# A change to a kernel

A Trainium2 kernel in raw Bass. Each change is traced through the code before it is run; then its result is given, and at the end why.

## The inputs

From the reference program:

~~~python
kernel_name = 'mk_xattn_ffn_d2_seqx_r8_c8d6c7'
~~~

The reference program's inputs, by name, type and shape:

~~~text
x: float32 [8, 256, 128]
ctx_1024: float32 [8, 64, 128]
mask_Bx1x1xS2_ik0: int32 [8, 1, 1, 64]
mask_1x1xSxS2_ik0: int32 [1, 1, 256, 64]
L0_xattn_Wq: float32 [128, 128]
L0_xattn_Wk: float32 [128, 128]
L0_xattn_Wv: float32 [128, 128]
L0_xattn_Wp: float32 [128, 128]
L0_xattn_bp: float32 [128]
L0_ffn_Wg: float32 [128, 16]
L0_ffn_bg: float32 [16]
L0_ffn_bias: float32 [16]
L0_ffn_W1: float32 [16, 128, 256]
L0_ffn_b1: float32 [16, 256]
L0_ffn_W2: float32 [16, 256, 128]
L0_ffn_b2: float32 [16, 128]
L1_xattn_Wq: float32 [128, 128]
L1_xattn_bq: float32 [128]
L1_xattn_Wk: float32 [128, 128]
L1_xattn_bk: float32 [128]
L1_xattn_Wv: float32 [128, 128]
L1_xattn_bv: float32 [128]
L1_ffn_Wg: float32 [128, 8]
L1_ffn_W1: float32 [8, 128, 512]
L1_ffn_b1: float32 [8, 512]
L1_ffn_W2: float32 [8, 512, 128]
L1_ffn_b2: float32 [8, 128]
~~~

## The kernel

This version passes the check below. Parts that the changes do not touch are left out, as marked.

~~~python
from contextlib import ExitStack
import concourse.bass as bass
from concourse import mybir
ALU = mybir.AluOpType
ACT = mybir.ActivationFunctionType
AX = mybir.AxisListType
F32 = mybir.dt.float32
BF16 = mybir.dt.bfloat16
I32 = mybir.dt.int32
U32 = mybir.dt.uint32
P = 128
B, S, D = 8, 256, 128
S2 = 64
H, DH = 16, 8
TOK = B * S
NT = TOK // P
QT = S // P
NC = H // 2
SCALE = DH ** -0.5
EPS = 1e-5
Q_PART = [0, 0, 0, 1, 1, 2]
K_PART = [0, 1, 2, 0, 1, 0]
NP = len(Q_PART)
KR = NP * 2 * DH
MASK = 2.0 ** 100
E0N, F0 = 16, 256
UP0 = TOK
REG0 = 2 * TOK + P
PAD0 = E0N * REG0
U = 8
NB0 = 2 * TOK // P + E0N
E1N, F1, CAP = 8, 512, 256
UP1 = 2 * CAP
REG1 = 3 * CAP
ROW = D + 1
# ... lines 36 to 38 left out
def tensors(nc, ctx):
    m = Named()
    def sb(name, shape, dt=F32):
        return ctx.enter_context(nc.sbuf_tensor(name, shape, dt))
    m.ident = sb("ident", [P, P])
    m.identb = sb("identb", [P, P], BF16)
# ... lines 45 to 51 stand in the diff
    m.ids = sb("ids", [P, NT, 2], I32)
    m.side = sb("side", [P, 3, QT, 2])
    m.padrow = sb("padrow", [P, 2 * ROW])
    m.grid = sb("grid", [1, NB0, E0N])
    m.wq, m.wk, m.wv = ([sb(f"{w}{L}", [P, P]) for L in (0, 1)] for w in ("wq", "wk", "wv"))
# ... lines 57 to 70 stand in the diff
    m.b1_0 = sb("b1_0", [P, E0N * F0])
    m.b2_0 = sb("b2_0", [P, E0N * D])
    m.b1_1 = sb("b1_1", [P, E1N, 4])
    m.x = sb("x", [P, NT, D])
    m.ctxr = sb("ctxr", [P, 4, P])
    m.ctxT = sb("ctxT", [P, 512])
# ... lines 77 to 80 left out
    m.mi = sb("mi", [P, 2, S2], I32)
    m.mf = sb("mf", [P, 2, S2])
    m.pi = sb("pi", [S2, B], I32)
    m.pf = sb("pf", [S2, B])
    m.subT = sb("subT", [S2, S])
    m.live = sb("live", [P, B, S], BF16)
    m.mb = sb("mb", [S2, B, S], BF16)
# ... lines 88 to 109 left out
    m.attT = sb("attT", [P, 2, S])
    m.xl = sb("xl", [P, 2, 2, QT, ROW])
    m.xlT = sb("xlT", [P, 2, S])
    m.lg = sb("lg", [P, NT, E0N])
# ... lines 114 to 147 left out
    m.w1_1 = m.w1_0[:, :].rearrange("p (e f) -> p e f", e=E1N)
    m.w2_1 = m.w2_0[:, :, :].rearrange("p g (e d) -> p (g e d)", e=E0N).rearrange("p (e g d) -> p e g d", e=E1N, g=4)
    m.b2_1 = m.b2_0[:, 0:E1N * D]
    m.yl = m.hT[:, 0, :].rearrange("p (n k t d) -> p n k t d", n=2, k=2, t=QT)
    m.zero = m.hT[:, 0, :]
    m.keep = m.hT[0:S2, 1, :].bitcast(BF16).rearrange("p (b q) -> p b q", b=B)
    m.kf = m.xbT[:, :, :].rearrange("p n q -> p (n q)")
    m.kr = m.hb[:, :, :].rearrange("p n q -> p (n q)")
    m.self32 = m.pT[0:80, 0:4, :].rearrange("p c q -> p (c q)")
    m.ctxD = m.pT[:, 4:8, :].rearrange("p c q -> p (c q)").rearrange("p (b k) -> p b k", b=B)
# ... lines 158 to 160 left out
def mixture_kernel(nc, a, out):
    with ExitStack() as ctx:
        m = tensors(nc, ctx)
        xs0 = nc.dram_tensor("xs0", [PAD0 + P, ROW], F32).ap()
        xs1 = nc.dram_tensor("xs1", [E1N * REG1, ROW], F32).ap()
# ... lines 166 to 182 stand in the diff
        sem.k_split = ctx.enter_context(nc.semaphore("k_split"))
        sem.krep_in = ctx.enter_context(nc.semaphore("krep_in"))
        sem.kst_ok = ctx.enter_context(nc.semaphore("kst_ok"))
        sem.v_ps = ctx.enter_context(nc.semaphore("v_ps"))
        sem.v_ok = ctx.enter_context(nc.semaphore("v_ok"))
        sem.sub_ps = ctx.enter_context(nc.semaphore("sub_ps"))
        sem.keep_ok = ctx.enter_context(nc.semaphore("keep_ok"))
        sem.live_ps = ctx.enter_context(nc.semaphore("live_ps"))
        sem.live_ok = ctx.enter_context(nc.semaphore("live_ok"))
        sem.var1 = ctx.enter_context(nc.semaphore("var1"))
        sem.guess1 = ctx.enter_context(nc.semaphore("guess1"))
        sem.xn_ok = ctx.enter_context(nc.semaphore("xn_ok"))
        sem.xn_ps = ctx.enter_context(nc.semaphore("xn_ps"))
        sem.xnT_ok = ctx.enter_context(nc.semaphore("xnT_ok"))
        sem.q_ps = ctx.enter_context(nc.semaphore("q_ps"))
        sem.qf_ok = ctx.enter_context(nc.semaphore("qf_ok"))
        sem.qh_ok = ctx.enter_context(nc.semaphore("qh_ok"))
        sem.qr_ok = ctx.enter_context(nc.semaphore("qr_ok"))
        sem.qm_ok = ctx.enter_context(nc.semaphore("qm_ok"))
        sem.ql_ok = ctx.enter_context(nc.semaphore("ql_ok"))
        sem.a_ps = ctx.enter_context(nc.semaphore("a_ps"))
        sem.mx_ok = ctx.enter_context(nc.semaphore("mx_ok"))
        sem.mx_ps = ctx.enter_context(nc.semaphore("mx_ps"))
        sem.rm_ok = ctx.enter_context(nc.semaphore("rm_ok"))
        sem.t_ps = ctx.enter_context(nc.semaphore("t_ps"))
        sem.pT_ok = ctx.enter_context(nc.semaphore("pT_ok"))
        sem.o_ps = ctx.enter_context(nc.semaphore("o_ps"))
        sem.oT_ok = ctx.enter_context(nc.semaphore("oT_ok"))
        sem.on_ps = ctx.enter_context(nc.semaphore("on_ps"))
        sem.att_ok = ctx.enter_context(nc.semaphore("att_ok"))
        sem.at_ps = ctx.enter_context(nc.semaphore("at_ps"))
        sem.attT_ok = ctx.enter_context(nc.semaphore("attT_ok"))
        sem.pj_ps = ctx.enter_context(nc.semaphore("pj_ps"))
        sem.x1_ok = ctx.enter_context(nc.semaphore("x1_ok"))
        sem.var2 = ctx.enter_context(nc.semaphore("var2"))
        sem.guess2 = ctx.enter_context(nc.semaphore("guess2"))
        sem.xl_ok = ctx.enter_context(nc.semaphore("xl_ok"))
        sem.xl2_ok = ctx.enter_context(nc.semaphore("xl2_ok"))
        sem.xl_ps = ctx.enter_context(nc.semaphore("xl_ps"))
        sem.xlT_ok = ctx.enter_context(nc.semaphore("xlT_ok"))
        sem.lg_ps = ctx.enter_context(nc.semaphore("lg_ps"))
        sem.lg_ok = ctx.enter_context(nc.semaphore("lg_ok"))
        sem.oh_ok = ctx.enter_context(nc.semaphore("oh_ok"))
        sem.rank_ps = ctx.enter_context(nc.semaphore("rank_ps"))
        sem.slot_ok = ctx.enter_context(nc.semaphore("slot_ok"))
        sem.cnt_ps = ctx.enter_context(nc.semaphore("cnt_ps"))
        sem.gate_d = ctx.enter_context(nc.semaphore("gate_d"))
        sem.gate_e = ctx.enter_context(nc.semaphore("gate_e"))
        sem.gate_ok = ctx.enter_context(nc.semaphore("gate_ok"))
        sem.table_ok = ctx.enter_context(nc.semaphore("table_ok"))
        sem.pad_ok = ctx.enter_context(nc.semaphore("pad_ok"))
        sem.padded = ctx.enter_context(nc.semaphore("padded"))
        sem.mbc_ok = ctx.enter_context(nc.semaphore("mbc_ok"))
        sem.bx_ps = ctx.enter_context(nc.semaphore("bx_ps"))
        sem.bxT_ok = ctx.enter_context(nc.semaphore("bxT_ok"))
        sem.place_ok = ctx.enter_context(nc.semaphore("place_ok"))
        sem.bh_ps = ctx.enter_context(nc.semaphore("bh_ps"))
        sem.bh_ok = ctx.enter_context(nc.semaphore("bh_ok"))
        sem.bt_ps = ctx.enter_context(nc.semaphore("bt_ps"))
        sem.bhT_ok = ctx.enter_context(nc.semaphore("bhT_ok"))
        sem.by_ps = ctx.enter_context(nc.semaphore("by_ps"))
        sem.by_ok = ctx.enter_context(nc.semaphore("by_ok"))
        sem.ex_ps = ctx.enter_context(nc.semaphore("ex_ps"))
        sem.exT_ok = ctx.enter_context(nc.semaphore("exT_ok"))
        sem.eh_ps = ctx.enter_context(nc.semaphore("eh_ps"))
        sem.ehT_ok = ctx.enter_context(nc.semaphore("ehT_ok"))
        sem.ey_ps = ctx.enter_context(nc.semaphore("ey_ps"))
        sem.ey_ok = ctx.enter_context(nc.semaphore("ey_ok"))
        sem.eb_in = ctx.enter_context(nc.semaphore("eb_in"))
        sem.xo_ok = ctx.enter_context(nc.semaphore("xo_ok"))
# ... lines 253 to 258 stand in the diff
        wq, wk, wv, vb = m.wq, m.wk, m.wv, m.vb
        EN = [E0N, E1N]
# ... lines 261 to 264 left out
        def eight(engine, table, j, top):
# ... lines 266 to 273 stand in the diff
        def store(sp, b):
            sp.wait_ge(sem.xo_ok, b + 1)
            sp.dma_start(out.rearrange("b s d -> (b s) d")[b * S:(b + 1) * S, :].rearrange("(t p) d -> p t d", p=P),
# ... lines 277 to 323 stand in the diff
                if n >= 2:
                    sp.wait_ge(sem.t_ps, 4 * (n - 1))
                for i, part in enumerate(Q_PART):
                    sp.wait_ge(ready[part], n + 1)
                    sp.dma_start(m.qst[16 * i:16 * i + 16, n % 2, :, :], src[part][:, n % 2, :]).then_inc(qst_in[n % 2], 16)
            def back_rows(L, b):
                n = B * L + b
                if b == 0:
                    for done in back[L]:
                        sp.wait_ge(done, 16 * (NB0 if L == 0 else 2 * E1N) // len(back[L]))
                if n >= 2:
                    sp.wait_ge(sem.mbc_ok, n - 1)
                for k in range(2):
# ... lines 337 to 343 stand in the diff
                sp.dma_start(xs0[bass.ds(r, P), :], m.padrow[:, 0:ROW]).then_inc(sem.padded, 16)
# ... lines 345 to 347 left out
            sp.wait_ge(sem.padded, 16 * E0N)
            sp.wait_ge(sem.filled, 16 * (1 + E1N + 4))
            def load_block(j, u, wait):
# ... lines 351 to 355 left out
                sp.dma_start(m.xb[:, u, :], xs0[bass.ds(r, P), :]).then_inc(xb_in[u], 16)
            row = []
# ... lines 358 to 372 stand in the diff
            for e in range(E1N):
# ... lines 374 to 376 left out
                for h in range(2):
                    sp.dma_start(m.xb[:, 2 * (e % 4) + h, :], xs1[bass.ds(r + h * P, P), :]).then_inc(xb_in[e % 4], 16)
# ... lines 379 to 383 left out
            sp.wait_ge(sem.stored, 16 * B)
# ... lines 385 to 420 stand in the diff
                if L == 0 and b >= 2:
# ... lines 422 to 426 left out
                for t in range(QT):
                    i = pe.transpose(PM[:, t * P:(t + 1) * P], m.xn[:, n % 2, t, :], m.ident[:])
# ... lines 429 to 434 stand in the diff
                if L == 0 and b >= 2:
                    pe.wait_ge(sem.x1_ok, b - 1)
                mm(PJ[:, 0:S], wq[L][:], m.xnT[:, n % 2, :]).then_inc(sem.q_ps, 1)
            def scores(L, b, u):
                n, t, g = B * L + b, u // 2, u % 2
                if u == 0:
                    pe.wait_ge(sem.kst_ok, L + 1)
                    pe.wait_ge(qst_in[n % 2], 16 * NP * (n // 2 + 1))
# ... lines 443 to 490 left out
            def att_transpose(L, b):
# ... lines 492 to 495 left out
                for t in range(QT):
# ... lines 497 to 508 stand in the diff
                pe.wait_ge(sem.xl_ok, n + 1)
# ... lines 510 to 515 left out
            def router(L, b):
                n = B * L + b
                pe.wait_ge(sem.xlT_ok, n + 1)
# ... lines 519 to 528 stand in the diff
                pe.wait_ge(sem.oh_ok, n + 1)
                o = [PG[:, 64 + t * w:64 + (t + 1) * w] for t in range(QT)]
# ... lines 531 to 534 left out
                mm(o[1], m.onesb[:], m.s1[:, n % 2, :, 0:EN[L]], start=False, stop=True, skip_group_check=True).then_inc(sem.rank_ps, 1)
            def counts(L):
                pe.wait_ge(sem.slot_ok, B * (L + 1))
                mm(PG[:, 0:2 * EN[L]], m.onesb[:], m.s2[:, (B - 1) % 3, :, 0:EN[L]]).then_inc(sem.cnt_ps, 1)
            def order(L):
                o = [(scores, 0, 0), (scores, 0, 1)]
                if L == 0:
                    o += [(att_transpose, -1)]
                o += [(scores, 0, 2)]
                if L == 0:
                    o += [(project, -1)]
                o += [(scores, 0, 3), (xn_transpose, 1), (q_product, 1), (max_transpose, 0), (scores_T, 0, 0),
# ... lines 547 to 553 stand in the diff
                if first <= 0:
                    wait(pe, sem.bxT_ok, s - 1)
                    pe.wait_ge(xb_in[u], (s - u) * (16 // U) + 16)
                    pe.transpose(bank(0, 0)[:, 0:P], m.xb[:, u, 0:D], m.ident[:]).then_inc(sem.bx_ps, 1)
# ... lines 558 to 592 left out
            def expert_h(e):
                pe.wait_ge(sem.exT_ok, e + 1)
                for g in range(4):
                    if 4 * e + g >= 4:
                        pe.wait_ge(sem.ehT_ok, 4 * e + g - 3)
                    mm(m.ps[g][:, 0:S], m.w1_1[:, e, g * P:(g + 1) * P], m.xbT[:, e % 2, :]).then_inc(sem.eh_ps, 1)
            def expert_y(e):
# ... lines 600 to 603 left out
                for t in range(2):
                    for g in range(4):
                        i = mm(o[:, t * P:(t + 1) * P], m.hT[:, e % 2, g * S + t * P:g * S + (t + 1) * P], m.w2_1[:, e, g, :],
# ... lines 607 to 613 stand in the diff
                    expert_h(e)
                if e + 1 < E1N:
# ... lines 616 to 619 left out
        def _(dve):
            done = [0]
            def then(i):
                done[0] += 1
                i.then_inc(sem.v_step, 1)
# ... lines 625 to 647 stand in the diff
                    dve.wait_ge(sem.t_ps, 4 * B)
# ... lines 649 to 688 stand in the diff
                    i = dve.bn_stats(st[:, n % 2, t, :], m.x[:, 2 * b + t, :])
# ... lines 690 to 693 left out
                ts(ve[:, n % 2, :], mv[:, n % 2, :, 1], EPS, None, ALU.add).then_inc(ready, 1)
# ... lines 695 to 701 left out
            def combine(L, b):
                n = B * L + b
                dve.wait_ge(yl_in[n % 2], 32 * (n // 2 + 1))
                for k in range(2):
                    for t in range(QT):
                        x = m.x[:, 2 * b + t, :]
                        i = stt(x, m.yl[:, n % 2, k, t, :], m.wt[:, k, 2 * b + t:2 * b + t + 1], x, ALU.mult, ALU.add)
                    if k == 0:
                        then(i)
# ... lines 711 to 720 stand in the diff
                root(0, n, sem.guess1)
# ... lines 722 to 725 left out
                i.then_inc(sem.xn_ok, 1)
# ... lines 727 to 730 left out
            def q_rest(L, b):
                n = B * L + b
                dve.wait_ge(sem.qh_ok, n + 1)
                src = m.qf[:, n % 2, :] if L else PJ[:, 0:S]
# ... lines 735 to 748 left out
            def normalise(L, b):
# ... lines 750 to 755 left out
                tt(m.att[:, n % 2, :, :, :], o[:, :, 0:16].rearrange("p g (h d) -> p g h d", h=2),
                   m.rec[:, n % 2, :, :].unsqueeze(3).broadcast_to([P, 16, 2, DH]), ALU.mult).then_inc(sem.att_ok, 1)
            def residual(L, b):
                n = B * L + b
# ... lines 760 to 765 stand in the diff
                    add = m.att[:, n % 2, :, :, :].rearrange("p (t c) h d -> p t (c h d)", t=QT)
                tt(x, x, add, ALU.add).then_inc(sem.x1_ok, 1)
                dve.wait_ge(sem.x1_ok, n + 1)
                statistics(1, n, b, sem.var2)
            def normal2(L, b):
# ... lines 771 to 778 left out
                for t in range(QT):
                    i = ts(m.xl[:, n % 2, 0, t, 0:D], m.x[:, 2 * b + t, :], m.mv[:, 1, n % 2, t, 0:1], m.rs[:, 1, n % 2, t:t + 1],
                           ALU.subtract, ALU.mult)
                i.then_inc(sem.xl_ok, 1)
# ... lines 783 to 789 stand in the diff
                for t in range(2 * b, 2 * b + 2):
                    i = dve.max_index(m.i8[:, t, :], m.v8[:, t, :], m.lg[:, t, 0:E])
# ... lines 792 to 796 left out
                tt(m.s2[:, b % 3, :, 0:E], m.s1[:, n % 2, :, 0:E], m.oh[:, n % 2, 1, :, 0:E], ALU.add).then_inc(sem.oh_ok, 1)
            def places(L, b):
                n, E = B * L + b, EN[L]
# ... lines 800 to 808 left out
                dst = m.slot[:, 2 * b:2 * b + 2, :]
# ... lines 810 to 834 left out
            def table(L):
                dve.wait_ge(sem.cnt_ps, L + 1)
                E = EN[L]
# ... lines 838 to 864 left out
                ts(m.blk_e[:, 0:NB0], m.be[:], float(E0N - 1), None, ALU.min).then_inc(sem.table_ok, 1)
            def order(L):
                o = [(maximum, 0, 0), (maximum, 0, 1), (normal1, 1), (maximum, 0, 2), (residual, -1), (maximum, 0, 3)]
# ... lines 868 to 874 stand in the diff
            keys(1)
            def block_step(s, u, first=1, last=3):
                if last >= 1 and first <= 1:
# ... lines 878 to 881 left out
                    dve.tensor_copy(m.place[:, s - 1:s], m.xb[:, (u - 1) % U, D:ROW].bitcast(I32)).then_inc(sem.place_ok, 1)
                    dve.wait_ge(sem.bh_ps, s)
                    wait(dve, sem.bt_ps, s - 2)
                    dve.tensor_tensor(m.hb[:, (u - 1) % 2, :], m.ps[2 + (u - 1) % 2][:, 0:F0],
                                      m.b1_0[:, bass.ds(e * F0, F0)], ALU.add).then_inc(sem.bh_ok, 1)
                if last >= 3:
                    e = expert[s - 3]
                    v = (u - 3) % U
                    dve.wait_ge(sem.by_ps, s - 2)
# ... lines 891 to 897 stand in the diff
                block_step(s, s % U, first=max(0, s - NB0 + 1), last=s)
# ... lines 899 to 905 stand in the diff
                    dve.wait_ge(back[1][e % 4], 32 * (e // 4))
                for t in range(2):
                    i = tt(m.yb[:, 2 * (e % 4) + t, :], [PJ, PG][e % 2][:, t * P:(t + 1) * P], m.b2_1[:, e * D:(e + 1) * D], ALU.add)
# ... lines 909 to 913 left out
        def _(act):
            fn = act.activation
            def copy(o, i):
                return fn(o, i, ACT.Copy)
# ... lines 918 to 962 left out
            def attT(L, b):
# ... lines 964 to 966 left out
            def xlT(L, b):
# ... lines 968 to 970 left out
                copy(m.xlT[:, n % 2, :], PM[:, 0:S]).then_inc(sem.xlT_ok, 1)
            def order(L):
                o = [(attT, -1)] if L == 0 else []
                return o + [(xnT, 1), (guess2, -1), (q_high, 1), (maxima, 0), (q_middle, 1), (weights, 0, 0), (weights, 0, 1),
                            (xlT, -1), (weights, 0, 2), (weights, 0, 3), (guess1, 2), (sums, 0)]
            def gates(L):
                act.wait_ge(sem.gate_d, L + 1)
                if L == 1:
# ... lines 979 to 985 stand in the diff
                if first <= 0:
# ... lines 987 to 989 left out
                if last >= 2 and first <= 2:
                    act.wait_ge(sem.bt_ps, s - 1)
                    wait(act, sem.by_ps, s - 3)
                    act.activation(m.hT[:, u % 2, 0:F0], m.ps[4 + u % 2][:, 0:F0], ACT.Relu).then_inc(sem.bhT_ok, 1)
# ... lines 994 to 1002 left out
            for e in range(E1N):
                for g in range(4):
# ... lines 1005 to 1007 left out
                    fn(m.hT[:, e % 2, g * S:(g + 1) * S], m.ps[g][:, 0:S], ACT.Gelu_apprx_tanh,
                       bias=m.b1_1[:, e, g:g + 1]).then_inc(sem.ehT_ok, 1)
# ... lines 1010 to 1012 left out
        def _(pool):
            def send(L):
# ... lines 1015 to 1020 stand in the diff
                                     m.ids[:, 2 * b:2 * b + 2, :].rearrange("p t k -> p k t")).then_inc(sem.g_step, 1)
# ... lines 1022 to 1027 left out
                                                    oob_is_err=False).then_inc(sent[L][n % 2], 16)
            last_place = pool.to_reg(2 * TOK - 1)
# ... lines 1030 to 1036 stand in the diff
                pool.wait_ge(sem.by_ok, j + 1)
                return_rows(0, m.yb[:, u, :], m.place[:, j:j + 1], back[0][u])
            pool.wait_ge(sem.filled, 16 * (1 + E1N + 4))
# ... lines 1040 to 1048 left out
def constants():
    import numpy as np
    sel = np.zeros((80, NC, 2, S2), np.float32)
# ... lines 1052 to 1056 left out
    hmask = np.zeros((KR, 2), np.float32)
    for r in range(KR):
        hmask[r, r % 16 // DH] = 1.0
    ids = (p[:, None, None] + P * np.arange(NT)[None, :, None] + TOK * np.arange(2)[None, None, :]).astype(np.int32)
    side = np.zeros((P, 3, QT, 2), np.float32)
# ... lines 1062 to 1066 left out
    return {"c_ident": np.eye(P, dtype=np.float32), "c_upper": np.triu(np.ones((P, P), np.float32), 1),
            "c_sel": sel.reshape(80, NC * P), "c_hmask": hmask,
            "c_iota": np.tile(np.arange(E0N, dtype=np.float32), (P, 1)), "c_ids": ids, "c_side": side,
            "c_pad": pad.reshape(P, 2 * ROW),
            "c_grid": np.tile(np.arange(NB0, dtype=np.float32)[:, None], (1, 1, E0N)).reshape(1, NB0, E0N)}
# ... lines 1072 to 1076 left out
    data = {n: np.asarray(inputs[n]) for n in _DATA}
    for w in ("Wq", "Wk", "Wv"):
        data[f"L1_xattn_{w}"] = data[f"L1_xattn_{w}"].T
    for L in (0, 1):
# ... lines 1081 to 1094 left out
~~~

## The check

Each version is built for the chip and then run in the instruction-level simulator with its race detector on. The run must end, and the outputs must be finite and agree with the reference within bounds. A version can fail by a data race, a semaphore race, a deadlock, NaN or inf, wrong values, a read of memory that it has not written, or a refusal by the build. The simulator fills memory that was never written with NaN and refuses most reads of bytes that still belong to an earlier tile.

## Change 1, to the kernel above

~~~diff
--- before.py
+++ after.py
@@ -45,7 +45,6 @@
     m.upper = sb("upper", [P, P], BF16)
     m.upperf = sb("upperf", [P, P])
     m.onesb = sb("onesb", [P, P], BF16)
-    m.ones1 = sb("ones1", [1, P])
     m.sel = sb("sel", [80, NC, P], BF16)
     m.hmask = sb("hmask", [KR, 2])
     m.iota_e = sb("iota_e", [P, E0N])
@@ -57,14 +56,13 @@
     m.vb = [sb(f"vb{L}", [P, B, NC, 32]) for L in (0, 1)]
     m.kst = sb("kst", [KR, B, NC, 2, S2], BF16)
     m.wp = sb("wp", [P, P])
-    m.bp = sb("bp", [1, P])
+    m.bp = sb("bp", [P, P])
     m.bq = sb("bq", [P, 1])
     m.bk = sb("bk", [P, 1])
-    m.bv = sb("bv", [1, P])
+    m.bv = sb("bv", [P, P])
     m.wg0 = sb("wg0", [P, E0N])
-    m.bg0 = sb("bg0", [1, E0N])
-    m.bias0 = sb("bias0", [1, E0N])
-    m.bgs = sb("bgs", [1, E0N])
+    m.bg0 = sb("bg0", [P, 2, E0N])
+    m.bgs = sb("bgs", [P, E0N])
     m.wg1 = sb("wg1", [P, E1N])
     m.w1_0 = sb("w1_0", [P, E0N * F0])
     m.w2_0 = sb("w2_0", [P, 2, E0N * D])
@@ -166,17 +164,25 @@
         ys = [nc.dram_tensor(f"ys{L}", [2 * TOK, D], F32).ap() for L in (0, 1)]
         PA, PT_, PO, PM, PJ, PG = m.ps[0:2], m.ps[2:4], m.ps[4], m.ps[5], m.ps[6], m.ps[7]
         sem = Named()
+        sem.in_q = ctx.enter_context(nc.semaphore("in_q"))
+        sem.in_l1 = ctx.enter_context(nc.semaphore("in_l1"))
+        sem.in_small = ctx.enter_context(nc.semaphore("in_small"))
+        sem.zero_ok = ctx.enter_context(nc.semaphore("zero_ok"))
+        sem.vb_ok = ctx.enter_context(nc.semaphore("vb_ok"))
+        sem.sub_ok = ctx.enter_context(nc.semaphore("sub_ok"))
+        sem.xp_ok = ctx.enter_context(nc.semaphore("xp_ok"))
+        sem.mb_ok = ctx.enter_context(nc.semaphore("mb_ok"))
+        sem.v0_ok = ctx.enter_context(nc.semaphore("v0_ok"))
+        sem.mb0_ok = ctx.enter_context(nc.semaphore("mb0_ok"))
         sem.in_const = ctx.enter_context(nc.semaphore("in_const"))
         sem.in_ctx = ctx.enter_context(nc.semaphore("in_ctx"))
         sem.in_mask = ctx.enter_context(nc.semaphore("in_mask"))
         sem.in_ffn = ctx.enter_context(nc.semaphore("in_ffn"))
         sem.in_w1 = ctx.enter_context(nc.semaphore("in_w1"))
-        sem.in_x = ctx.enter_context(nc.semaphore("in_x"))
         sem.filled = ctx.enter_context(nc.semaphore("filled"))
         sem.v_step = ctx.enter_context(nc.semaphore("v_step"))
         sem.a_step = ctx.enter_context(nc.semaphore("a_step"))
         sem.g_step = ctx.enter_context(nc.semaphore("g_step"))
-        sem.const_ok = ctx.enter_context(nc.semaphore("const_ok"))
         sem.ctx_ps = ctx.enter_context(nc.semaphore("ctx_ps"))
         sem.ctx_ok = ctx.enter_context(nc.semaphore("ctx_ok"))
         sem.k_ps = ctx.enter_context(nc.semaphore("k_ps"))
@@ -253,6 +259,7 @@
         sem.stored = ctx.enter_context(nc.semaphore("stored"))
         def sems(name, n):
             return [ctx.enter_context(nc.semaphore(f"{name}{i}")) for i in range(n)]
+        in_x = sems("in_x", 4)
         qst_in, yl_in, xb_in = sems("qst_in", 2), sems("yl_in", 2), sems("xb_in", U)
         sent = [sems("sent_a", 2), sems("sent_b", 2)]
         back = [sems("back_a", U), sems("back_b", 4)]
@@ -266,8 +273,8 @@
             return nc.values_load_multi_w_load_instructions(
                 table[0:1, j:j + 8], engines=[engine], min_val=0, max_val=top,
                 skip_runtime_bounds_check_because="table() bounds them")[1]
-        def steps(L, order):
-            for i in range(-2, B + 1):
+        def steps(L, order, first=-2, end=B + 1):
+            for i in range(first, end):
                 for stage, lead, *more in order:
                     if 0 <= i + lead < B:
                         stage(L, i + lead, *more)
@@ -277,47 +284,43 @@
                          m.x[:, 2 * b:2 * b + 2, :]).then_inc(sem.stored, 16)
         @block.sync
         def _(sp):
-            consts = [(m.ident[:], a["c_ident"]), (m.upperf[:], a["c_upper"]), (m.self32[:], a["c_sel"]),
-                      (m.hmask[:], a["c_hmask"]), (m.iota_e[:], a["c_iota"]), (m.ids[:], a["c_ids"]),
-                      (m.side[:], a["c_side"]), (m.padrow[:], a["c_pad"]), (m.grid[:], a["c_grid"])]
-            sp.dma_start(m.ctxr[:], a["ctx_1024"].rearrange("b k d -> (b k) d").rearrange("(t p) d -> p t d", p=P)).then_inc(sem.in_ctx, 16)
-            for dst, src in consts:
-                sp.dma_start(dst, src).then_inc(sem.in_const, 16)
-            for L, n in ((0, "L0_xattn_"), (1, "L1_xattn_")):
-                for w, k in ((wq, "Wq"), (wk, "Wk"), (wv, "Wv")):
-                    sp.dma_start(w[L][:], a[n + k]).then_inc(sem.in_ctx, 16)
-            sp.dma_start(m.bk[:], a["L1_xattn_bk"]).then_inc(sem.in_ctx, 16)
-            sp.dma_start(m.bq[:], a["L1_xattn_bq"]).then_inc(sem.in_ctx, 16)
-            sp.dma_start(m.bv[:], a["L1_xattn_bv"].rearrange("(o d) -> o d", o=1)).then_inc(sem.in_ctx, 16)
-            sp.dma_start(m.x[:], a["x"].rearrange("b s d -> (b s) d").rearrange("(t p) d -> p t d", p=P)).then_inc(sem.in_x, 16)
-            sp.dma_start(m.mi[:], a["mask_1x1xSxS2_ik0"].rearrange("a b q k -> (a b q) k").rearrange("(t p) k -> p t k", p=P)).then_inc(sem.in_mask, 16)
-            sp.dma_start(m.pi[:], a["mask_Bx1x1xS2_ik0"]).then_inc(sem.in_mask, 16)
-            row = lambda n: a[n].rearrange("(o d) -> o d", o=1)
-            for dst, src in ((m.wp[:], a["L0_xattn_Wp"]), (m.bp[:], row("L0_xattn_bp")), (m.wg0[:], a["L0_ffn_Wg"]),
-                             (m.bg0[:], row("L0_ffn_bg")), (m.bias0[:], row("L0_ffn_bias")), (m.wg1[:], a["L1_ffn_Wg"]),
-                             (m.w1_0[:].rearrange("p (e f) -> p e f", e=E0N), a["L0_ffn_W1"].rearrange("e d f -> d e f")),
-                             (m.w2_0[:, 0].rearrange("p (e d) -> p e d", e=E0N), a["L0_ffn_W2"][:, 0:P, :].rearrange("e f d -> f e d")),
-                             (m.w2_0[:, 1].rearrange("p (e d) -> p e d", e=E0N), a["L0_ffn_W2"][:, P:2 * P, :].rearrange("e f d -> f e d")),
-                             (m.b1_0[:], a["L0_ffn_b1"].rearrange("e f -> (e f)").partition_broadcast(P)),
-                             (m.b2_0[:], a["L0_ffn_b2"].rearrange("e d -> (e d)").partition_broadcast(P)),
-                             (m.b1_1[:], a["c_b1T"])):
-                sp.dma_start(dst, src).then_inc(sem.in_ffn, 16)
-            sp.wait_ge(sem.in_const, 16 * len(consts))
-            sp.dma_start(xs0[PAD0:PAD0 + P, :], m.padrow[:, 0:ROW]).then_inc(sem.filled, 16)
-            for e in range(E1N):
-                sp.dma_start(xs1[e * REG1 + CAP:e * REG1 + 2 * CAP, :].rearrange("(p r) d -> p (r d)", r=2),
+            for dst, src in ((m.ident[:], a["c_ident"]),
+                             (m.ctxr[:], a["ctx_1024"].rearrange("b k d -> (b k) d").rearrange("(t p) d -> p t d", p=P)),
+                             (wk[0][:], a["L0_xattn_Wk"]), (wv[0][:], a["L0_xattn_Wv"])):
+                sp.dma_start(dst, src).then_inc(sem.in_ctx, 16)
+            def load_x(g):
+                sp.dma_start(m.x[:, 4 * g:4 * g + 4, :], a["x"].rearrange("b s d -> (b s) d")[2 * g * S:2 * (g + 1) * S, :]
+                             .rearrange("(t p) d -> p t d", p=P)).then_inc(in_x[g], 16)
+            load_x(0)
+            sp.dma_start(wq[0][:], a["L0_xattn_Wq"]).then_inc(sem.in_q, 16)
+            def ffn_weights(L, b):
+                E, EE = slice(2 * b, 2 * b + 2), 2 * b
+                for dst, src in ((m.w1_0[:, EE * F0:(EE + 2) * F0].rearrange("p (e f) -> p e f", e=2), a["L0_ffn_W1"][E].rearrange("e d f -> d e f")),
+                                 (m.w2_0[:, 0, EE * D:(EE + 2) * D].rearrange("p (e d) -> p e d", e=2), a["L0_ffn_W2"][E, 0:P, :].rearrange("e f d -> f e d")),
+                                 (m.w2_0[:, 1, EE * D:(EE + 2) * D].rearrange("p (e d) -> p e d", e=2), a["L0_ffn_W2"][E, P:2 * P, :].rearrange("e f d -> f e d")),
+                                 (m.b1_0[:, EE * F0:(EE + 2) * F0], a["L0_ffn_b1"][E].rearrange("e f -> (e f)").partition_broadcast(P)),
+                                 (m.b2_0[:, EE * D:(EE + 2) * D], a["L0_ffn_b2"][E].rearrange("e d -> (e d)").partition_broadcast(P))):
+                    sp.dma_start(dst, src).then_inc(sem.in_ffn, 16)
+            def fill(L, b):
+                if b == 0:
+                    sp.wait_ge(sem.in_const, 16 * 8)
+                    sp.wait_ge(sem.zero_ok, 1)
+                    sp.dma_start(xs0[PAD0:PAD0 + P, :], m.padrow[:, 0:ROW]).then_inc(sem.filled, 16)
+                sp.dma_start(xs1[b * REG1 + CAP:b * REG1 + 2 * CAP, :].rearrange("(p r) d -> p (r d)", r=2),
                              m.padrow[:]).then_inc(sem.filled, 16)
-            sp.wait_ge(sem.const_ok, 1)
-            for i in range(4):
-                sp.dma_start(ys[1][i * 1024:(i + 1) * 1024, :].rearrange("(p r) d -> p (r d)", r=8),
-                             m.zero).then_inc(sem.filled, 16)
-            for L in (0, 1):
+                if b % 2:
+                    i = b // 2
+                    sp.dma_start(ys[1][i * 1024:(i + 1) * 1024, :].rearrange("(p r) d -> p (r d)", r=8),
+                                 m.zero).then_inc(sem.filled, 16)
+            def k_rows(L):
                 for i, part in enumerate(K_PART):
                     sp.wait_ge(sem.k_split, 3 * L + part + 1)
                     if i == 0 and L == 1:
                         sp.wait_ge(sem.kst_ok, 1)
                     sp.dma_start(m.krep[16 * i:16 * i + 16, :, :, :].rearrange("r c b k -> r c (b k)"),
                                  [m.kh, m.km, m.kl][part][:, :]).then_inc(sem.krep_in, 16)
+            k_rows(0)
+            load_x(1)
             def q_rows(L, b):
                 n = B * L + b
                 src, ready = [m.qh, m.qm, m.ql], [sem.qh_ok, sem.qm_ok, sem.ql_ok]
@@ -337,7 +340,13 @@
                     sp.dma_start(m.yl[:, n % 2, k, :, :],
                                  ys[L][k * TOK + b * S:k * TOK + (b + 1) * S, :].rearrange("(t p) d -> p t d", p=P)
                                  ).then_inc(yl_in[n % 2], 16)
-            steps(0, [(q_rows, 1)])
+            steps(0, [(q_rows, 1)], end=1)
+            k_rows(1)
+            load_x(2)
+            load_x(3)
+            ffn_weights(0, 0)
+            steps(0, [(q_rows, 1), (ffn_weights, 0), (fill, 0)], first=1)
+            fill(0, 0)
             sp.wait_ge(sem.pad_ok, 1)
             for e in range(E0N):
                 r = sp.value_load(m.pad_r[0:1, e:e + 1], min_val=0, max_val=PAD0)
@@ -358,15 +367,18 @@
             for j in range(NB0):
                 load_block(j, j % U, j - U + 1 if j >= U else None)
             sp.wait_ge(sem.by_ok, NB0)
-            for dst, src in ((m.w1_1, a["L1_ffn_W1"].rearrange("e d f -> d e f")),
-                             (m.w2_1, a["L1_ffn_W2"].rearrange("e (c p) d -> p e c d", p=P)),
-                             (m.b2_1, a["L1_ffn_b2"].rearrange("e d -> (e d)").partition_broadcast(P))):
-                sp.dma_start(dst, src).then_inc(sem.in_w1, 16)
+            def expert_weights(L, e):
+                sp.dma_start(m.w1_1[:, e, :], a["L1_ffn_W1"][e]).then_inc(sem.in_w1, 16)
+                sp.dma_start(m.w2_1[:, e, :, :], a["L1_ffn_W2"][e].rearrange("(c p) d -> p c d", p=P)).then_inc(sem.in_w1, 16)
+                if e == 0:
+                    sp.dma_start(m.b2_1, a["L1_ffn_b2"].rearrange("e d -> (e d)").partition_broadcast(P)).then_inc(sem.in_w1, 16)
             for i in range(-2, B + 1):
                 if 0 <= i + 2 < B:
                     back_rows(0, i + 2)
                 if 0 <= i + 1 < B:
                     q_rows(1, i + 1)
+                if 0 <= i < B:
+                    expert_weights(1, i)
             sp.wait_ge(sem.table_ok, 2)
             for done in sent[1]:
                 sp.wait_ge(done, 16 * NT)
@@ -385,36 +397,35 @@
         @block.tensor
         def _(pe):
             mm = pe.matmul
-            pe.wait_ge(sem.in_const, 16 * 9)
-            pe.wait_ge(sem.in_ctx, 16 * 10)
+            pe.wait_ge(sem.in_ctx, 16 * 4)
             for t in range(4):
                 i = pe.transpose(PA[0][:, t * P:(t + 1) * P], m.ctxr[:, t, :], m.ident[:])
             i.then_inc(sem.ctx_ps, 1)
             pe.wait_ge(sem.ctx_ok, 1)
-            pe.wait_ge(sem.const_ok, 1)
+            mm(PA[1][:, :], wk[0][:], m.ctxT[:]).then_inc(sem.k_ps, 1)
             for L in (0, 1):
                 if L == 1:
-                    pe.wait_ge(sem.k_split, 3)
-                mm(PA[1][:, :], wk[L][:], m.ctxT[:]).then_inc(sem.k_ps, 1)
+                    pe.wait_ge(sem.in_l1, 16 * 6)
                 for g in range(2):
                     if L == 1:
                         pe.wait_ge(sem.v_ok, g + 1)
                     for b in range(4):
-                        o = PT_[g][:, b * P:(b + 1) * P]
-                        i = mm(o, m.ctxD[:, 4 * g + b, :], wv[L][:], start=True, stop=(L == 0))
-                        if L == 1:
-                            i = mm(o, m.ones1[:], m.bv[:], start=False, stop=True)
+                        i = mm(PT_[g][:, b * P:(b + 1) * P], m.ctxD[:, 4 * g + b, :], wv[L][:])
                     i.then_inc(sem.v_ps, 1)
             pe.wait_ge(sem.keep_ok, 1)
             for t in range(2):
-                i = pe.transpose(PM[0:S2, t * P:(t + 1) * P], m.mf[:, t, :], m.ident[:])
+                i = pe.transpose(PG[0:S2, t * P:(t + 1) * P], m.mf[:, t, :], m.ident[:])
             i.then_inc(sem.sub_ps, 1)
-            pe.wait_ge(sem.keep_ok, 2)
-            for g in range(4):
-                if g >= 2:
-                    pe.wait_ge(sem.live_ok, g - 1)
-                mm([PJ, PG][g % 2][:], m.onesb[0:S2, :], m.keep[:, 2 * g:2 * g + 2, :]).then_inc(sem.live_ps, 1)
-            pe.wait_ge(sem.live_ok, 4)
+            def masks_and_keys():
+                pe.wait_ge(sem.k_split, 1)
+                pe.wait_ge(sem.keep_ok, 2)
+                pe.wait_ge(sem.qr_ok, 1)
+                for g in range(4):
+                    mm([PA[0], PA[1], PO, PJ][g][:], m.onesb[0:S2, :], m.keep[:, 2 * g:2 * g + 2, :]).then_inc(sem.live_ps, 1)
+                pe.wait_ge(sem.v_ok, 4)
+                mm(PT_[0][:, :], wk[1][:], m.ctxT[:]).then_inc(sem.k_ps, 1)
+                pe.wait_ge(sem.live_ok, 4)
+                pe.wait_ge(sem.k_split, 4)
             def xn_transpose(L, b):
                 n = B * L + b
                 pe.wait_ge(sem.xn_ok, n + 1)
@@ -429,6 +440,8 @@
                 i.then_inc(sem.xn_ps, 1)
             def q_product(L, b):
                 n = B * L + b
+                if n == 0:
+                    pe.wait_ge(sem.in_q, 16)
                 pe.wait_ge(sem.xnT_ok, n + 1)
                 if n >= 1:
                     pe.wait_ge(sem.qr_ok, n)
@@ -497,12 +510,11 @@
                     i = pe.transpose(PM[:, t * P:(t + 1) * P], m.att[:, b % 2, 8 * t:8 * t + 8, :, :], m.ident[:])
                 i.then_inc(sem.at_ps, 1)
             def project(L, b):
-                pe.wait_ge(sem.in_ffn, 16 * 12)
+                pe.wait_ge(sem.in_small, 16 * 7)
                 pe.wait_ge(sem.attT_ok, b + 1)
                 pe.wait_ge(sem.qr_ok, b + 1 if b == B - 1 else b + 2)
                 for t in range(QT):
-                    mm(PJ[:, t * P:(t + 1) * P], m.attT[:, b % 2, t * P:(t + 1) * P], m.wp[:], start=True, stop=False)
-                    i = mm(PJ[:, t * P:(t + 1) * P], m.ones1[:], m.bp[:], start=False, stop=True)
+                    i = mm(PJ[:, t * P:(t + 1) * P], m.attT[:, b % 2, t * P:(t + 1) * P], m.wp[:])
                 i.then_inc(sem.pj_ps, 1)
             def xl_transpose(L, b):
                 n = B * L + b
@@ -519,10 +531,7 @@
                 pe.wait_ge(sem.rm_ok, B * L + min(b + 1, B - 1) + 1)
                 for t in range(QT):
                     o = PG[:, t * EN[L]:(t + 1) * EN[L]]
-                    i = mm(o, m.xlT[:, n % 2, t * P:(t + 1) * P], [m.wg0, m.wg1][L][:], start=True, stop=(L == 1))
-                    if L == 0:
-                        mm(o, m.ones1[:], m.bg0[:], start=False, stop=False)
-                        i = mm(o, m.ones1[:], m.bias0[:], start=False, stop=True)
+                    i = mm(o, m.xlT[:, n % 2, t * P:(t + 1) * P], [m.wg0, m.wg1][L][:])
                 i.then_inc(sem.lg_ps, 1)
             def ranks(L, b):
                 n, w = B * L + b, 2 * EN[L]
@@ -547,7 +556,9 @@
                       (scores_T, 0, 1), (xl_transpose, -1), (scores_T, 0, 2), (scores_T, 0, 3), (router, -1),
                       (values, 0), (o_transpose, 0), (ranks, -1)]
                 return o
-            steps(0, order(0))
+            steps(0, order(0), end=0)
+            masks_and_keys()
+            steps(0, order(0), first=0)
             counts(0)
             def block_step(s, u, first=0, last=3):
                 bank = lambda group, back: m.ps[2 * group + (u - back) % 2]
@@ -607,7 +618,7 @@
                                start=(g == 0), stop=(g == 3))
                 i.then_inc(sem.ey_ps, 1)
             pe.wait_ge(sem.table_ok, 2)
-            pe.wait_ge(sem.in_w1, 48)
+            pe.wait_ge(sem.in_w1, 16 * (2 * E1N + 1))
             expert_x(0)
             for e in range(E1N + 1):
                 if e < E1N:
@@ -625,23 +636,13 @@
                 dve.wait_ge(sem.v_step, done[0])
             tt, ts, stt, copy = dve.tensor_tensor, dve.tensor_scalar, dve.scalar_tensor_tensor, dve.tensor_copy
             dve.memset(m.onesb[:], 1.0)
-            dve.memset(m.ones1[:], 1.0)
             dve.memset(m.rm[:], 0.0)
             dve.memset(m.s2[:], 0.0)
-            dve.memset(m.zero, 0.0)
-            for v in vb:
-                then(dve.memset(v[:], 0.0))
-                dve.memset(v[0:64, :, :, 16:17], 1.0)
-                dve.memset(v[64:128, :, :, 17:18], 1.0)
-            dve.wait_ge(sem.in_const, 16 * 9)
-            copy(m.identb[:], m.ident[:])
-            copy(m.upper[:], m.upperf[:])
-            then(copy(m.sel[:].rearrange("p c k -> p (c k)"), m.self32[:]))
             dve.wait_ge(sem.ctx_ps, 1)
+            copy(m.ctxT[:], PA[0][:])
             for h in range(2):
-                copy(m.ctxD.rearrange("p b (h k) -> p b h k", h=2)[:, :, h, :], PA[0][:].rearrange("p (b k) -> p b k", b=B))
-            copy(m.ctxT[:], PA[0][:]).then_inc(sem.ctx_ok, 1)
-            dve.memset(m.u[:], 0.0).then_inc(sem.const_ok, 1)
+                i = copy(m.ctxD.rearrange("p b (h k) -> p b h k", h=2)[:, :, h, :], PA[0][:].rearrange("p (b k) -> p b k", b=B))
+            i.then_inc(sem.ctx_ok, 1)
             def keys(L):
                 dve.wait_ge(sem.krep_in, 16 * NP * (L + 1))
                 if L == 1:
@@ -649,40 +650,50 @@
                 for h in range(2):
                     i = ts(m.kst[:, :, :, h, :], m.krep[:].rearrange("r c b k -> r b c k"), m.hmask[:, h:h + 1], None, ALU.mult)
                 i.then_inc(sem.kst_ok, 1)
-            dve.wait_ge(sem.in_ctx, 16 * 10)
-            for L in (0, 1):
+            def split_keys(L):
+                if L == 1:
+                    dve.wait_ge(sem.in_l1, 16 * 6)
+                    dve.wait_ge(sem.krep_in, 16 * NP)
                 dve.wait_ge(sem.k_ps, L + 1)
-                if L == 1:
-                    dve.wait_ge(sem.krep_in, 16 * NP)
-                then(ts(m.kf[:], PA[1][:], m.bk[:, 0:1] if L else 0.0, None, ALU.add))
+                then(ts(m.kf[:], [PA[1], PT_[0]][L][:], m.bk[:, 0:1] if L else 0.0, None, ALU.add))
                 copy(m.kh[:], m.kf[:]).then_inc(sem.k_split, 1)
                 dve.wait_ge(sem.k_split, 3 * L + 1)
                 then(tt(m.kr[:], m.kf[:], m.kh[:], ALU.subtract))
                 copy(m.km[:], m.kr[:]).then_inc(sem.k_split, 1)
                 dve.wait_ge(sem.k_split, 3 * L + 2)
                 tt(m.kl[:], m.kr[:], m.km[:], ALU.subtract).then_inc(sem.k_split, 1)
+            def split_values(L):
+                if L == 1:
+                    dve.wait_ge(sem.in_l1, 16 * 6)
                 for g in range(2):
                     dve.wait_ge(sem.v_ps, 2 * L + g + 1)
-                    src = PT_[g][:].rearrange("p (b c h d) -> p b c h d", b=4, c=NC, h=2)
-                    copy(vb[L][0:64, 4 * g:4 * g + 4, :, 0:8], src[0:64, :, :, 0, :])
-                    copy(vb[L][64:128, 4 * g:4 * g + 4, :, 8:16], src[64:128, :, :, 1, :]).then_inc(sem.v_ok, 1)
-                if L == 0:
-                    keys(0)
+                    for h in range(2):
+                        rows = slice(64 * h, 64 * h + 64)
+                        src = PT_[g][rows, :].rearrange("p (b c h d) -> p b c h d", b=4, c=NC, h=2)[:, :, :, h, :]
+                        dst = vb[L][rows, 4 * g:4 * g + 4, :, 8 * h:8 * h + 8]
+                        if L == 0:
+                            i = copy(dst, src)
+                        else:
+                            bv = m.bv[rows, :].rearrange("p (c h d) -> p c h d", c=NC, h=2)[:, :, h, :]
+                            i = tt(dst, src, bv.unsqueeze(1).broadcast_to([64, 4, NC, DH]), ALU.add)
+                    i.then_inc(sem.v_ok, 1)
+            def constants_and_live():
+                dve.wait_ge(sem.in_const, 16 * 8)
+                copy(m.identb[:], m.ident[:])
+                copy(m.upper[:], m.upperf[:])
+                for g in range(4):
+                    dve.wait_ge(sem.live_ps, g + 1)
+                    ts(m.live[:, 2 * g:2 * g + 2, :], [PA[0], PA[1], PO, PJ][g][:].rearrange("p (b q) -> p b q", b=2), 1.0, None,
+                       ALU.min).then_inc(sem.live_ok, 1)
+            split_keys(0)
+            dve.wait_ge(sem.vb_ok, 1)
+            split_values(0)
             dve.wait_ge(sem.in_mask, 32)
+            ts(m.pf[:], m.pi[:], 0.0, None, ALU.not_equal)
             ts(m.mf[:], m.mi[:], 0.0, None, ALU.not_equal).then_inc(sem.keep_ok, 1)
-            then(ts(m.pf[:], m.pi[:], 0.0, None, ALU.not_equal))
-            dve.wait_ge(sem.sub_ps, 1)
-            then(copy(m.subT[:], PM[0:S2, 0:S]))
-            for b in range(B):
-                i = ts(m.keep[:, b, :], m.subT[:], m.pf[:, b:b + 1], None, ALU.mult)
-            i.then_inc(sem.keep_ok, 1)
-            for g in range(4):
-                dve.wait_ge(sem.live_ps, g + 1)
-                ts(m.live[:, 2 * g:2 * g + 2, :], [PJ, PG][g % 2][:].rearrange("p (b q) -> p b q", b=2), 1.0, None,
-                   ALU.min).then_inc(sem.live_ok, 1)
-            dve.wait_ge(sem.keep_ok, 2)
-            dve.wait_ge(sem.live_ok, 4)
-            then(stt(m.mb[:], m.keep[:], 1.0, m.live[0:S2, :, :], ALU.subtract, ALU.mult))
+            dve.wait_ge(sem.in_const, 16 * 8)
+            copy(m.sel[:].rearrange("p c k -> p (c k)"), m.self32[:])
+            split_values(1)
             def statistics(v, n, b, ready):
                 st, mv, ve = m.st[:, v], m.mv[:, v], m.ve[:, v]
                 for t in range(QT):
@@ -711,10 +722,12 @@
                 i.then_inc(sem.mbc_ok, 1)
                 dve.wait_ge(sem.mbc_ok, n + 1)
             def statistics1(L, b):
-                if L == 0 and b == 0:
-                    dve.wait_ge(sem.in_x, 16)
+                if L == 0:
+                    dve.wait_ge(in_x[b // 2], 16)
                 if L == 1:
                     combine(0, b)
+                    if b == 0:
+                        dve.wait_ge(sem.mb_ok, 1)
                 statistics(0, B * L + b, b, sem.var1)
             def normal1(L, b):
                 n = B * L + b
@@ -760,6 +773,7 @@
                 x = m.x[:, 2 * b:2 * b + 2, :]
                 if L == 0:
                     dve.wait_ge(sem.pj_ps, b + 1)
+                    dve.wait_ge(sem.xp_ok, b + 1)
                     add = PJ[:, 0:S].rearrange("p (t d) -> p t d", t=QT)
                 else:
                     dve.wait_ge(sem.att_ok, n + 1)
@@ -783,7 +797,8 @@
             def choose(L, b):
                 n, E = B * L + b, EN[L]
                 dve.wait_ge(sem.lg_ps, n + 1)
-                then(copy(m.lg[:, 2 * b:2 * b + 2, 0:E], PG[:, 0:2 * E].rearrange("p (t e) -> p t e", t=QT)))
+                lg, src = m.lg[:, 2 * b:2 * b + 2, 0:E], PG[:, 0:2 * E].rearrange("p (t e) -> p t e", t=QT)
+                then(copy(lg, src) if L else tt(lg, src, m.bgs[:].unsqueeze(1).broadcast_to([P, QT, E]), ALU.add))
                 for t in range(2 * b, 2 * b + 2):
                     i = dve.max(m.v8[:, t, :], m.lg[:, t, 0:E])
                 then(i)
@@ -868,7 +883,13 @@
                 if L == 1:
                     o += [(q_biased, 1)]
                 return o + [(q_rest, 1), (normal2, -1), (q_low, 1), (statistics1, 2), (choose, -1), (normalise, 0), (places, -1)]
-            steps(0, order(0))
+            steps(0, order(0), end=0)
+            constants_and_live()
+            keys(0)
+            split_keys(1)
+            dve.wait_ge(sem.in_small, 16 * 7)
+            tt(m.bgs[:], m.bg0[:, 0, :], m.bg0[:, 1, :], ALU.add)
+            steps(0, order(0), first=0)
             gates(0)
             table(0)
             dve.memset(m.s2[:, 2, :, :], 0.0)
@@ -891,7 +912,7 @@
                     wait(dve, back[0][v], (s - 3 - v) * (16 // U))
                     dve.tensor_tensor(m.yb[:, v, :], m.ps[6 + (u - 3) % 2][:, 0:D],
                                       m.b2_0[:, bass.ds(e * D, D)], ALU.add).then_inc(sem.by_ok, 1)
-            dve.wait_ge(sem.in_ffn, 16 * 12)
+            dve.wait_ge(sem.in_ffn, 16 * 5 * B)
             dve.wait_ge(sem.table_ok, 1)
             expert = []
             for s in range(1, NB0 + 3):
@@ -899,7 +920,7 @@
             steps(1, order(1))
             gates(1)
             table(1)
-            dve.wait_ge(sem.in_w1, 48)
+            dve.wait_ge(sem.in_w1, 16 * (2 * E1N + 1))
             for e in range(E1N):
                 dve.wait_ge(sem.ey_ps, e + 1)
                 if e >= 4:
@@ -979,7 +1000,23 @@
                     fn(m.wa[:], m.wa[:], ACT.Exp)
                 fn(m.wc[:], m.wd[:], ACT.Exp).then_inc(sem.gate_e, 1)
             act.preload_act_table_set("natural_log_exp_and_others")
-            act.wait_ge(sem.const_ok, 1)
+            for dst, src in ((m.upperf[:], a["c_upper"]), (m.self32[:], a["c_sel"]), (m.hmask[:], a["c_hmask"]),
+                             (m.iota_e[:], a["c_iota"]), (m.ids[:], a["c_ids"]), (m.side[:], a["c_side"]),
+                             (m.padrow[:], a["c_pad"]), (m.grid[:], a["c_grid"])):
+                act.dma_start(dst, src).then_inc(sem.in_const, 16)
+            act.dma_start(m.mi[:], a["mask_1x1xSxS2_ik0"].rearrange("a b q k -> (a b q) k").rearrange("(t p) k -> p t k", p=P)).then_inc(sem.in_mask, 16)
+            act.dma_start(m.pi[:], a["mask_Bx1x1xS2_ik0"]).then_inc(sem.in_mask, 16)
+            for dst, src in ((wv[1][:], a["L1_xattn_Wv"]), (wk[1][:], a["L1_xattn_Wk"]), (wq[1][:], a["L1_xattn_Wq"]),
+                             (m.bk[:], a["L1_xattn_bk"]), (m.bq[:], a["L1_xattn_bq"]),
+                             (m.bv[:], a["L1_xattn_bv"].partition_broadcast(P))):
+                act.dma_start(dst, src).then_inc(sem.in_l1, 16)
+            for dst, src in ((m.wp[:], a["L0_xattn_Wp"]), (m.bp[:], a["L0_xattn_bp"].partition_broadcast(P)),
+                             (m.wg0[:], a["L0_ffn_Wg"]), (m.bg0[:, 0, :], a["L0_ffn_bg"].partition_broadcast(P)),
+                             (m.bg0[:, 1, :], a["L0_ffn_bias"].partition_broadcast(P)), (m.wg1[:], a["L1_ffn_Wg"]),
+                             (m.b1_1[:], a["c_b1T"])):
+                act.dma_start(dst, src).then_inc(sem.in_small, 16)
+            act.wait_ge(sem.sub_ps, 1)
+            copy(m.subT[:], PG[0:S2, 0:S]).then_inc(sem.sub_ok, 1)
             steps(0, order(0))
             gates(0)
             def block_step(s, u, first=0, last=3):
@@ -1015,6 +1052,8 @@
                 for b in range(B):
                     n = B * L + b
                     xl = m.xl[:, n % 2]
+                    if L == 0 and b + 2 < B:
+                        add_bias(b + 2)
                     pool.wait_ge(sem.xl_ok, n + 1)
                     pool.tensor_copy(xl[:, 1, :, 0:D], xl[:, 0, :, 0:D])
                     pool.tensor_copy(xl[:, :, :, D:ROW].bitcast(I32).rearrange("p k t o -> p k (t o)"),
@@ -1030,7 +1069,33 @@
             def return_rows(L, rows, places, done):
                 pool.indirect_dma_start(ys[L], bass.IndirectOffsetOnAxis(ap=places.bitcast(U32), axis=0), rows, None,
                                         bounds_check=last_place, oob_is_err=False).then_inc(done, 16)
-            pool.wait_ge(sem.in_const, 16 * 9)
+            pool.memset(vb[0][:], 0.0)
+            pool.memset(vb[1][:], 0.0).then_inc(sem.v0_ok, 1)
+            pool.wait_ge(sem.v0_ok, 1)
+            for v in vb:
+                pool.memset(v[0:64, :, :, 16:17], 1.0)
+                i = pool.memset(v[64:128, :, :, 17:18], 1.0)
+            i.then_inc(sem.vb_ok, 1)
+            pool.wait_ge(sem.vb_ok, 1)
+            pool.memset(m.zero, 0.0).then_inc(sem.zero_ok, 1)
+            pool.wait_ge(sem.keep_ok, 1)
+            pool.wait_ge(sem.sub_ok, 1)
+            for b in range(B):
+                i = pool.tensor_scalar(m.keep[:, b, :], m.subT[:], m.pf[:, b:b + 1], None, ALU.mult)
+            i.then_inc(sem.keep_ok, 1)
+            pool.wait_ge(sem.live_ok, 4)
+            pool.wait_ge(sem.keep_ok, 2)
+            pool.tensor_scalar(m.keep[:], m.keep[:], -1.0, None, ALU.add).then_inc(sem.mb0_ok, 1)
+            pool.wait_ge(sem.mb0_ok, 1)
+            pool.tensor_tensor(m.mb[:], m.keep[:], m.live[0:S2, :, :], ALU.mult).then_inc(sem.mb_ok, 1)
+            pool.wait_ge(sem.in_const, 16 * 8)
+            pool.wait_ge(sem.in_small, 16 * 7)
+            def add_bias(b):
+                pool.wait_ge(sem.xn_ok, b + 1)
+                x = m.x[:, 2 * b:2 * b + 2, :]
+                pool.tensor_tensor(x, x, m.bp[:].unsqueeze(1).broadcast_to([P, QT, D]), ALU.add).then_inc(sem.xp_ok, 1)
+            add_bias(0)
+            add_bias(1)
             send(0)
             for j in range(NB0):
                 u = j % U
~~~

### Trace

1. Hunks in order.
 - Allocation: `ones1` and `bias0` go; `bp`, `bv`, `bgs` gain partitions; `bg0` becomes [P, 2, 16].
 - Semaphores: ten added, `in_x` becomes four, `const_ok` goes. `steps` gains `first`/`end`.
 - SP: loads reordered; `ffn_weights`, `fill`, `k_rows`, `load_x` and `expert_weights` split up.
 - PE: bias matmuls gone; `masks_and_keys` uses PA, PO, PJ and PT_[0]; mask transpose goes to PG.
 - DVE: vb memsets, `keep`, `mb` and `memset(m.u)` gone; bias adds into `vb[1]` and `lg`.
 - ACT: 23 DMAs and the `subT` copy. Pool: vb fill, `m.zero`, `keep`, `mb`, `add_bias`.

2. Load counts. `in_ctx`: ident, ctxr, wk0, wv0 = 4, waited `16 * 4`. `in_const`: 8 entries. `in_l1`: wv, wk, wq, bk, bq, bv = 6. `in_small`: wp, bp, wg0, bg0 twice, wg1, b1_1 = 7. `in_ffn`: b=0 explicit, then i=1..7 in `steps(..., first=1)`, 8 x 5 = 40 = `5*B`. `in_w1`: 8 x 2 + 1 = 17. `filled`: 1 + 8 + 4 (b=1,3,5,7) = 13, matching `1 + E1N + 4`. Each wait is for the full total, so the Trainium skill's caution (DMA page) about intermediate DMA counts does not bite. `in_x[g]` has one DMA each.

3. Space. A [1, P] tensor already reserves its bytes on all partitions, so `bp`, `bv` and `bgs` do not grow; `ones1` (512 B) and `bias0` go, `bg0` gains 64 B. No growth.

4. Startup on PE and DVE. PE transposes into PA[0]; DVE copies to ctxT, ctxD and raises `ctx_ok`. PE writes `k_ps` 1 into PA[1], then `v_ps` 1, 2. DVE `split_keys(0)` raises `k_split` 1..3, waits `vb_ok`, and `split_values(0)` raises `v_ok` 1, 2. PE waits `v_ok` g+1 before the layer 1 values reuse PT_[g]. DVE raises `keep_ok` 1 and then runs `split_values(1)` on `v_ps` 3, 4, which PE issues before its `keep_ok` wait. No cycle.

5. Does `keep_ok` have a count that either producer can meet? DVE gives 1. Pool's increment follows `pool.wait_ge(sem.keep_ok, 1)` and `sub_ok`, which needs `sub_ps`, issued after PE's own wait for 1. The order is forced.

6. First trips, i=-2 and -1. DVE: statistics1(0), normal1(0), q_rest(0), q_low(0), statistics1(1). ACT copies subT, then guess1(0), xnT(0), q_high(0). PE: xn_transpose(0), q_product(0) after `in_q`. Then PE needs `k_split` 1, `keep_ok` 2, `qr_ok` 1; all three come from DVE and Pool work already reachable. DVE `constants_and_live` consumes `live_ps` 1..4. PE waits `v_ok` 4, writes PT_[0], then waits `live_ok` 4 and `k_split` 4. DVE `keys(0)` needs `krep_in` 96, which SP `k_rows(0)` supplies from `k_split` 1..3; then `split_keys(1)` takes `k_ps` 2. No cycle.

7. PSUM reuse. PA[0] was released by `ctx_ok`, PA[1] by `k_split` 1, since kf precedes kh through `then`. PJ is released by `qr_ok` 1, after `dve.wait_ge(sem.qh_ok, n + 1)`. PT_[0] is released by `v_ok` 4, and its later reuse by `k_split` 4. ACT's PG read is ordered before `keep_ok` 2. Closed by bank.

8. SP order: q_rows(0,0), q_rows(0,1), then `k_rows(1)`. q_rows(0,1) needs q_product(1) in trip i=0, after scores for block 0, which need `kst_ok` 1 and q_rows(0,0). `k_rows(1)` does not gate the layer 0 scores of block 0. No wait circle. krep is rewritten only after `kst_ok` 1; kh only after `krep_in` 96.

9. `fill(0, 0)` holds the waits for `in_const` and `zero_ok` but runs last. Does fill(0,1) read padrow and m.zero unguarded? It follows `k_rows(1)` and q_rows(0,2). Their DVE increments come after `dve.wait_ge(sem.in_const, 16 * 8)`, so padrow is ordered. For m.zero: Pool's memset precedes its keep instructions; `keep_ok` 2 leads to PE `live_ps`, then DVE, then `k_split` 4 on SP. The Trainium skill (GPSIMD page) says Q7 cores run apart, yet completion requires all eight, idle ones included, and each core finishes its share of N before N+1. So the later completion covers the memset. Indirect, but closed.

10. Pool's own chain. vb zero, wait `v0_ok`, ones, `vb_ok`. The keep multiplies read subT (`sub_ok`) and pf (written before mf on DVE). In-place `keep - 1` waits `live_ok` 4, so PE has read keep; then `mb0_ok`, then mb. Values -1/0 times live equal the old `(keep - 1) * live`. Operands are all SBUF, legal for GpSimd. DVE waits `mb_ok` before layer 1 statistics, ordering the later readers.

11. `add_bias(b)` writes x rows 2b, 2b+1 after `xn_ok` b+1, when normal1 has read them; residual waits `xp_ok` b+1. Middle trip b=4: issued in send iteration 2 before xl_ok 3, needs normal1(4) at i=3; residual(4) is at i=5. Last: b=7 in iteration 5, normal1(7) at i=6, residual at i=8. No deadlock, and (x + bp) + attention is the same sum.

12. Biases. `bgs` is summed on DVE after `in_small`; later own-engine waits precede choose. `bv` is added per 64-row half with PSUM as the only PSUM tensor input and equal start partitions. The values and logits keep their sums.

13. Aliases. ctxD and self32 lie in pT; both are read before scores start. w1_1, w2_1 and b2_1 are loaded after `by_ok` NB0, so block readers are finished. m.zero in hT is overwritten only after the `filled` wait precedes block loads.

14. `memset(m.u)` is removed. Does anything read m.u before another write? Its declaration and uses are in lines left out. This stays open; no printed line reads m.u. The same holds for any alias of kh/km/kl, now live longer.

15. Weighing: no printed line yields a fault. The riskiest new access is fill(0,1) reading m.zero ahead of the `zero_ok` wait, closed by SP's `k_split` waits in `k_rows(1)` through `keep_ok` 2. The residual risk is m.u, where a read of unwritten bytes would be refused. Forecast: the version passes.

Verdict before the run: it passes the check (chance of passing: 66 in 100).

### Result

The version passed the check.

## Why change 1 passed

A near version failed with a data race:

~~~text
RaceCondition: Serialization hazard (Pool instruction with Q7 core 0 writing SBUF partitions 64-79 then Pool instruction with Q7 core 4 writing SBUF partitions 64-79): the earlier instruction is Pool instruction #10 and engine Pool is only synchronized with Pool instructions through #6 when the current instruction issues; two Q7 cores both reading, or both writing, the same 16 SBUF partitions at the same time can corrupt data and hang the Pool engine (seen on trn2 hardware). Make the Pool engine wait for the earlier instruction's completion before it issues the current one.
Earlier instruction:
[cut]
~~~

From that version to this one:

~~~diff
--- before.py
+++ after.py
@@ -1077,4 +1077,5 @@
                 i = pool.memset(v[64:128, :, :, 17:18], 1.0)
             i.then_inc(sem.vb_ok, 1)
+            pool.wait_ge(sem.vb_ok, 1)
             pool.memset(m.zero, 0.0).then_inc(sem.zero_ok, 1)
             pool.wait_ge(sem.keep_ok, 1)
~~~

The easiest place to break is the Pool prologue. In a Pool compute instruction the Q7 cores are counted from the operand's start partition, a settled fact that the message illustrates. So `pool.memset(v[64:128, :, :, 17:18], 1.0)` puts core 0 on partitions 64-79, while `pool.memset(m.zero, 0.0)`, starting at partition 0, puts core 4 there. The buffers differ, so this is no data overlap. The rule, from the message, is that two cores must not both write the same 16 partitions at once. The Trainium skill's GPSIMD page adds that consecutive Pool instructions are no barrier between cores.

The line `pool.wait_ge(sem.vb_ok, 1)` after `i.then_inc(sem.vb_ok, 1)` makes Pool wait for the last `v[64:128]` memset before `m.zero`. The near version lacks only that line, and its message names core 0, then core 4, writing partitions 64-79; instruction #10 is likely the `v[64:128]` memset of `vb[1]`. `pool.wait_ge(sem.v0_ok, 1)` guards the opposite switch, from the whole-buffer memsets to the `v[64:128]` ones. Between the ones memsets, cores 0 to 3 alternate between halves, so no two cores share a partition group.

`m.zero` also reaches SP before its own `zero_ok` wait, through `keep_ok` 2, `live_ps` and `k_split`.

The trace in hindsight. The forecast was right, but its reasons miss the sharpest risk. Step 10 lists "vb zero, wait `v0_ok`, ones, `vb_ok`" without asking which Q7 core writes partitions 64-79, and step 15 names `fill(0,1)` as the riskiest access instead.

Recounted: 23 ACT loads (8 + 2 + 6 + 7), 40 for `in_ffn`, 17 for `in_w1`, 13 for `filled`; the trips in steps 8 and 11 also hold.

Step 14 rested on left-out lines: the removed `memset(m.u)` and possible aliases of kh, km and kl. The pass settles both for the simulator. It also accepts step 9's indirect ordering of `m.zero`; for the chip that rests on the GPSIMD page's completion account.

To carry over. When memsets move to Pool, map each operand's Q7 cores from its start partition, and check that a wait on completion or an explicit drain stands between any two memsets, consecutive or not, that put different cores on the same 16 partitions, even for different buffers.
